# A change to a kernel

A Trainium2 kernel in raw Bass. Each change is traced through the code before it is run; then its result is given, and at the end why.

## The inputs

From the reference program:

~~~python
kernel_name = 'mk_xattn_ffn_d1_seqx_r2_817f7c'
~~~

The reference program's inputs, by name, type and shape:

~~~text
x: float32 [4, 1024, 512]
ctx_1024: float32 [4, 1024, 512]
L0_ffn_W_r: float32 [512, 512]
L0_ffn_W_k: float32 [512, 512]
L0_ffn_W_v: float32 [512, 512]
L0_ffn_mu_r: float32 [512]
L0_ffn_mu_k: float32 [512]
~~~

## The kernel

This version passes the check below. Parts that the changes do not touch are left out, as marked.

~~~python
import concourse.bass as bass
from concourse import mybir
from contextlib import ExitStack
FP32 = mybir.dt.float32
BF16 = mybir.dt.bfloat16
FP16 = mybir.dt.float16
FP8 = mybir.dt.float8e5
FP8E4 = mybir.dt.float8e4
U8 = mybir.dt.uint8
FP32R = mybir.dt.float32r
ALU = mybir.AluOpType
ACT = mybir.ActivationFunctionType
B, N, C = 4, 1024, 512
P = 128
KC = C // P
JT = N // P
SEG, W = P // B, N * B // P
SKEW = 3
LV = SEG // JT
PADR = SKEW * (LV - 1)
ROWS = N + PADR
TB = 64
NT = 1120
NBLK = -(-NT // TB)
LEN = [min(TB, NT - TB * k) for k in range(NBLK)]
RING = 2 * TB
HALF = TB // 2
RAW = 4
RR = 8
BIG = 1e30
GAIN = 2.0**113
INSIDE, BESIDE = 120, 36
SPREAD, DIAG, UP = 2.0**-96, 2.0**-116, 2.0**-100
MAGIC = 12582912.0
NTILE = B * N // P
NIB = N // P
GT = 4
NG = NTILE // GT
FT = 2
FW = FT * P
FG = NTILE // FT
GB = JT // FT
assert NT % 2 == 0 and NT - 3 >= N - 1 + SKEW * (SEG - 1) and NBLK % 2 == 0 and N % TB == 0
MAP_AFTER = {(1, 3): (0, 1), (2, 3): (2,), (3, 3): (3,), (4, 2): (4,), (5, 1): (5,), (5, 3): (6,), (6, 2): (7,),
             (7, 0): (8,), (7, 3): (9,)}
PREP = {10: (7, 6), 11: (5, 4), 12: (3, 2), 13: (1, 0)}
WPREP = {14: range(0, 4), 15: range(4, 8), 16: range(8, 12)}
UC = 2
STAGES = tuple(range(N // P - UC, -1, -UC))
UNITS = [(c, b) for c in STAGES for b in range(B)]
EARLY = len(UNITS) - B
STAGE_BLOCK = [P * c // TB for c in STAGES]
LATER = EARLY - B
UNIT_AT = {STAGE_BLOCK[u // B] - 1 - u % B: u for u in range(LATER)}
UNIT_AT.update({STAGE_BLOCK[u // B] - u % B: u for u in range(LATER + 1, EARLY)})
ENDING = 9
BUILD_AFTER = {0: 1, 2: 2, 6: 3}
EBANK = (2, 3, 6, 7)
def pair(buf, r, lo, hi):
    ring = buf.shape[1]
    r %= ring
    if r == ring - 1:
        return buf[:, ring - 1::-(ring - 1), lo:hi]
    return buf[:, r:r + 2, lo:hi]
def pair_down(buf, r):
    r %= buf.shape[1]
    return buf[:, r:r + 2, W - 1::-1]
def dtw_ffn_kernel(nc, x, ctx_in, w_r, w_k, w_v, mu_r, mu_k, out):
    with ExitStack() as es:
        def sb(name, shape, dt=FP32):
            return es.enter_context(nc.sbuf_tensor(name, shape, dt))
        def sem(name):
            return es.enter_context(nc.semaphore(name))
        d_scr = nc.dram_tensor("d_scratch", (B * ROWS + NT - N, N), FP32, kind="Internal").ap()
        ch_scr = nc.dram_tensor("choice_scratch", (NBLK - 2, P, TB * (W + 1)), BF16, kind="Internal").ap()
        cnt_scr = nc.dram_tensor("count_scratch", (2 * P, NT), FP32, kind="Internal").ap()
        part_scr = nc.dram_tensor("part_scratch", (NIB, P, B, 2, C), FP32R, kind="Internal").ap()
        reg_a = sb("reg_a", [P, KC * B * N])
        with nc.sbuf_tensor("reg_b", [P, 30176], FP32) as reg_b:
            pass
        def operand(name, words):
            return sb(name, [P, words], FP32R)
        with nc.sbuf_tensor("before_halves", [P, 4096], FP32), nc.sbuf_tensor("halves", [P, 8 * C], FP32R) as halves:
            halves = halves.rearrange("p (a q c) -> p a q c", a=4, q=2)
        wT = [operand("w_high_part", 3 * KC * C), operand("w_low_part", 3 * KC * C)]
        slot = [operand("slot0", 4 * UC * C), operand("slot1", 4 * UC * C)]
        xk = [operand("xk_high", KC * FW), operand("xk_low", KC * FW)]
        kact = [operand("kact_high", KC * FW), operand("kact_low", KC * FW)]
        xr = [operand("xr_high", KC * FW), operand("xr_low", KC * FW)]
        sb("above", [P, 30176 - 6 * KC * C - 8 * UC * C - 6 * KC * FW])
        xk, kact, xr = ([t.rearrange("p (k t) -> p k t", k=KC) for t in x] for x in (xk, kact, xr))
        wT = [t.rearrange("p (m k c) -> p m k c", m=3, k=KC) for t in wT]
# ... lines 93 to 101 left out
        magic = sb("magic", [P, 3])
# ... lines 103 to 121 left out
        padm = sb("padm", [P, NT - N], BF16)
# ... lines 123 to 125 left out
        etmp = sb("etmp", [P, 4, C])
        def part(region, at, size, pattern=None, dt=FP32, **dims):
            a = region[:, at:at + size]
            if dt != FP32:
                a = a.bitcast(dt)
            return a.rearrange(pattern, **dims) if pattern else a
        filler = iota1[:, 0:C // 2].bitcast(BF16)
        xnT = part(reg_a, 0, KC * B * N, "p (k t) -> p k t", k=KC)
        acc = part(reg_a, 0, NTILE * C, "p (n c) -> p n c", n=NTILE)
# ... lines 135 to 140 left out
        raw = part(reg_b, 16512, RAW * TB * W // 2, "p (t w) -> p t w", FP16, t=RAW * TB)
        raw_bytes = part(reg_b, 16512, RAW * TB * W // 2, "p (t w z) -> p t w z", FP8, t=RAW * TB, w=W)
        raw_up, raw_leaves = raw_bytes[:, :, :, 0], raw_bytes[:, :, :, 1]
        choice = part(reg_b, 20608, RING * (W + 1) // 2, "p (t w) -> p t w", BF16, t=RING)
# ... lines 145 to 153 left out
        at = 6 * KC * C + 8 * UC * C + 6 * KC * FW
# ... lines 155 to 159 left out
        sig = [etmp[:, 2], etmp[:, 3]]
        sqj = work[:, 0:C]
        dist = work[:, :]
        mix = etmp[:, 0:2, :].rearrange("p a (k t) -> p (a k) t", t=FW)
        ps = [es.enter_context(nc.psum_tensor(f"ps{n}", [P, 512], FP32)) for n in range(8)]
# ... lines 165 to 183 left out
        aa_ready = sem("aa_ready")
        dve_step = sem("dve_step")
        d_in_psum = sem("d_in_psum")
        d_taken = sem("d_taken")
        d_staged = sem("d_staged")
        level_written = [sem(f"level_written{g}") for g in range(JT)]
        level_loaded = [sem(f"level_loaded{g}") for g in range(JT)]
        d_written = [sem(f"d_written{a}") for a in range(4)]
        d_loaded = [sem("d_loaded0"), sem("d_loaded1")]
        late_loaded = sem("late_loaded")
        fwd_block = sem("fwd_block")
        choice_mapped = sem("choice_mapped")
        choice_written = [sem("choice_written0"), sem("choice_written1")]
        choice_loaded = [sem("choice_loaded0"), sem("choice_loaded1")]
        halves_high = sem("halves_high")
        halves_in_psum = sem("halves_in_psum")
        halves_low = sem("halves_low")
        halves_written = [sem(f"halves_written{a}") for a in range(4)]
        w_in_psum = sem("w_in_psum")
        w_high = sem("w_high")
        w_rest = sem("w_rest")
        w_split = sem("w_split")
        bwd_block = sem("bwd_block")
        bwd_half = sem("bwd_half")
        bwd_ending = sem("bwd_ending")
# ... lines 209 to 223 left out
        late_pm_ready = sem("late_pm_ready")
# ... lines 225 to 234 left out
        mix_high = sem("mix_high")
        mix_split = sem("mix_split")
# ... lines 237 to 243 left out
        v_in_psum = sem("v_in_psum")
        rv_ready = sem("rv_ready")
        y_ready = sem("y_ready")
        y_written = sem("y_written")
        x_level = x.rearrange("b (g p) c -> g p b c", p=P)
        x_h = x.rearrange("b (g q p) c -> (b g) p q c", q=GT, p=P)
        out_h = out.rearrange("b (g q p) c -> (b g) p q c", q=FT, p=P)
# ... lines 251 to 253 left out
        TURN_BANK = (4, 5, 7)
        TURN_X = {g: GT * (g + (g > 0)) for g in range(JT)}
        TURN_CTX = {n: GT if n == 0 else GT * (JT + n) for n in range(NIB)}
        JOBS = JT + 2 * B * (NIB - 1)
        def written(n, h, b):
            o = 2 * B * (n - 1) + B * h + b
            return d_written[o % 4], 16 * (o // 4 + 1)
        def skewed(stage, b):
            return bass.AP(cnt_scr.tensor, SEG * b * NT + SKEW * (SEG - 1) + P * STAGES[stage] + 1,
                           [[NT - SKEW, SEG], [P * NT - 1, 2], [1, P * UC]])
        LATE = P + SKEW * SEG // 2
        def rows_needed(k):
            return min((TB * k + LEN[k] - 1) // P, NIB - 1)
        def lanes_from(b, lane, t, lanes, steps):
            q = SEG - 1 - lane
            return bass.AP(d_scr.tensor, (PADR + ROWS * b + t - SKEW * q) * N + W * q,
                           [[SKEW * N - W, lanes], [N, steps], [1, W]])
        block = es.enter_context(nc.Block())
        @block.sync
        def _(sp):
            def load_x(g):
                sp.dma_start(xs[g], x_level[g]).then_inc(x_loaded[g], 16)
            def load_ctx(n):
                if n >= 2:
                    sp.wait_ge(turned_in_psum, TURN_CTX[n - 2] + B)
                    sp.wait_ge(aa_ready, B * (n - 1))
                sp.dma_start(ctxn[n % 2], ctx_h[n]).then_inc(ctx_loaded[n % 2], 16)
            def load_level(g):
                sp.wait_ge(level_written[g], 16)
                for k in range(2):
                    t = max(TB * k, SKEW * LV * g)
                    if t >= TB * (k + 1):
                        continue
                    first = k == 0 or t > TB
                    for b in range(B):
                        lane = SEG - LV * (g + 1)
                        sp.dma_start(dring[SEG * b + lane:SEG * b + lane + LV, k, t - TB * k:TB, 0:W],
                                     lanes_from(b, lane, t, LV, TB * (k + 1) - t))\
                          .then_inc(level_loaded[g] if first else d_loaded[1], 16)
            load_x(0)
            load_ctx(0)
# ... lines 295 to 309 left out
            for k in range(2, NBLK):
# ... lines 311 to 323 left out
                else:
                    for b in range(B):
                        sp.wait_ge(*written(n, 0, b))
                        sp.wait_ge(*written(n, 1, b))
                        sp.dma_start(dring[SEG * b:SEG * b + SEG, k % 2, 0:LEN[k], 0:W],
                                     lanes_from(b, 0, TB * k, SEG, LEN[k])).then_inc(d_loaded[k % 2], 16)
                while at < min(NIB - 1, n + 3):
                    at += 1
# ... lines 332 to 345 left out
            for g in range(NG):
                sp.dma_start(acc[:, GT * g:GT * g + GT], x_h[g]).then_inc(x_again[g], 16)
            def load_choice(k):
                sp.dma_start(choice[:, TB * (k % 2):TB * (k % 2) + TB, :].rearrange("p t w -> p (t w)"), ch_scr[k])\
                  .then_inc(choice_loaded[k % 2], 16)
            sp.wait_ge(choice_written[0], 16 * (NBLK // 2 - 1))
            sp.wait_ge(choice_written[1], 16 * (NBLK // 2 - 1))
            sp.wait_ge(fwd_block, NBLK + 1)
            for k in reversed(range(NBLK)):
                i = NBLK - 1 - k
                sp.wait_ge(bwd_block, i + 1)
                if k >= 2:
                    load_choice(k - 2)
                sp.wait_ge(cnt_rounded, i + 1)
                sp.dma_start(cnt_h[:, :, TB * k:TB * k + LEN[k]], cnt[:, k % 2, :, 0:LEN[k]])\
                  .then_inc(cnt_written[k % 2], 16)
                if k in STAGE_BLOCK:
                    stage = STAGE_BLOCK.index(k)
                    sp.wait_ge(cnt_written[1], 16 * (i // 2 + 1))
                    sp.wait_ge(cnt_written[0], 16 * ((i + 1) // 2))
                    if stage:
                        sp.wait_ge(path_in_psum, stage)
                    for b in range(B if stage < len(STAGES) - 1 else B // 2):
                        sp.dma_start(cun[SEG * b:SEG * b + SEG], skewed(stage, b)).then_inc(cun_loaded, 16)
            for g in range(FG):
                sp.wait_ge(y_ready, FT * (g + 1))
                sp.dma_start(out_h[g], acc[:, FT * g:FT * g + FT]).then_inc(y_written, 16)
            sp.wait_ge(y_written, 16 * FG)
        @block.gpsimd
        def _(pool):
            steps = [0]
            def after(ins):
                steps[0] += 1
                ins.then_inc(pool_chain, 1)
                pool.wait_ge(pool_chain, steps[0])
            after(pool.memset(ident[:, :], 0.0))
            after(pool.affine_select(out=ident[:, :], in_=ident[:, :], compare_op=ALU.not_equal, fill=1.0,
                                     base=0, pattern=[[-1, P]], channel_multiplier=1))
            after(pool.iota(iota1[:, :], pattern=[[1, N]], base=1, channel_multiplier=0,
                            allow_small_or_imprecise_dtypes=True))
            after(pool.memset(tiny[:, :], 1e-34))
            after(pool.memset(one[:, :], 1.0))
            after(pool.tensor_copy(identw[:, :], ident[:, :]))
            after(pool.memset(sel[:, :, :], 1.0))
            after(pool.affine_select(out=sel[:, :, :], in_=sel[:, :, :], compare_op=ALU.is_ge, fill=0.0,
                                     base=0, pattern=[[-3, B], [0, P]], channel_multiplier=1))
            after(pool.affine_select(out=sel[:, :, :], in_=sel[:, :, :], compare_op=ALU.is_ge, fill=0.0,
                                     base=2, pattern=[[3, B], [0, P]], channel_multiplier=-1))
            pool.memset(eps[:, :], 1e-5).then_inc(const_ready, 1)
            after(pool.memset(dring[:, :, :, :], 0.0))
# ... lines 396 to 398 left out
            pool.dma_start(d_scr[B * ROWS:B * ROWS + NT - N].rearrange("i c -> (i c)").rearrange("(p c) -> p c", p=P),
                           dring[:, 0, 0:(NT - N) * N // P // W, 0:W]).then_inc(pad_written, 16)
            after(pool.memset(rrow[:, :, :], BIG))
            for b in range(B):
# ... lines 403 to 421 left out
            for g in range(JT):
# ... lines 423 to 429 left out
                after(pool.tensor_copy(bs[:, a, :, 1], bbr[:, a]))
                after(pool.tensor_tensor(bs[:, a, :, 2], bbr[:, a], bs[:, a, :, 1], ALU.subtract))
                pool.sem_inc(bs_ready, 1)
            pool.wait_ge(turned_in_psum, TURN_X[5] + GT)
            after(pool.memset(part(reg_b, 22720, 2 * pitch), 0.0))
            after(pool.memset(beside[:, :, 1], BESIDE))
            r = NT % RING
            after(pool.memset(ring[:, r, 1:W + 2], GAIN))
            for b in range(B):
                q = ring[SEG * b:SEG * b + SEG, r, W + 1:W + 2]
                after(pool.affine_select(out=q, in_=q, compare_op=ALU.not_equal, fill=-GAIN, base=1 - SEG,
                                         pattern=[[0, 1]], channel_multiplier=1))
            after(pool.memset(choice[:, :, W:W + 1], 0.0))
            pool.sem_inc(zero_ready, 1)
            def load_parts(u):
                c, b = UNITS[u]
                if u >= EARLY + 2:
                    pool.wait_ge(exp_in_psum, JT * (u - EARLY - 1))
                elif u >= 2:
                    pool.wait_ge(early_in_psum, JT * (u - 1))
                pool.dma_start(parts[u % 2], part_scr[c:c + UC, :, b].rearrange("i p q c -> p i q c"))\
                  .then_inc(parts_loaded[u % 2], 16)
            for a in range(4):
                pool.wait_ge(halves_written[a], 16 * NIB)
            pool.wait_ge(fwd_block, NBLK + 1)
            pool.wait_ge(choice_mapped, NBLK - 2)
            load_parts(0)
            load_parts(1)
            for u in range(EARLY):
                if u >= 1:
                    load_parts(u + 1)
                if u % B == B - 1 and u < LATER:
                    pool.wait_ge(cun_loaded, 16 * B * (u // B + 2))
                tile = JT * UNITS[u][1]
                for h in range(2):
                    if u < B:
                        pool.wait_ge(x_again[tile // GT + h], 16)
                    pool.wait_ge(early_taken, JT * u + 4 * h + 4)
                    if u:
                        pool.wait_ge(early_added[h], 16 * u)
                    pool.dma_start(acc[:, tile + 4 * h:tile + 4 * h + 4], estage[h],
                                   accum_op=ALU.add).then_inc(early_added[h], 16)
            load_parts(EARLY + 1)
            def low_mix(g, m, dst):
                for h in range(2):
                    n = 4 * g + 2 * m + h
                    pool.wait_ge(mix_high, n + 1)
                    pool.tensor_tensor(dst[1][:, 2 * h:2 * h + 2], mix[:, 2 * h:2 * h + 2],
                                       dst[0][:, 2 * h:2 * h + 2].bitcast(FP32), ALU.subtract).then_inc(mix_split, 1)
            low_mix(0, 0, xk)
            low_mix(0, 1, xr)
            for g in range(FG):
                for h in range(2):
                    n = 2 * g + h
                    pool.wait_ge(k_high, n + 1)
                    pool.tensor_tensor(kact[1][:, 2 * h:2 * h + 2], krelu[h].rearrange("p (k t) -> p k t", t=FW),
                                       kact[0][:, 2 * h:2 * h + 2].bitcast(FP32), ALU.subtract).then_inc(k_ready, 1)
                if g + 1 < FG:
                    low_mix(g + 1, 0, xk)
                    low_mix(g + 1, 1, xr)
                if g in (2, 6):
                    load_parts(EARLY + 2 + g // 4)
        @block.scalar
        def _(act):
            def first_deviation(g):
                act.wait_ge(stats_ready, g + 1)
                if g >= 4:
                    act.wait_ge(xn_ready, GT * (g - 3))
                act.activation(sd[:, g % 4], mv[:, g % 4, :, 1], ACT.Sqrt, bias=eps[:, 0:1]).then_inc(sd_ready, 1)
            def take_turned(q, dst):
                act.wait_ge(turned_in_psum, q + 1)
                act.activation(dst, ps[TURN_BANK[q % 3]][:, :].rearrange("p (k t) -> p k t", k=KC), ACT.Copy)\
                   .then_inc(turned, 1)
            def row_squares(n):
                act.wait_ge(ctx_loaded[n % 2], 16 * (n // 2 + 1))
                if n >= 2:
                    act.wait_ge(d_taken, JT + 2 * B * (n - 2))
                for b in range(B):
                    if B * n + b:
                        act.wait_ge(aa_ready, B * n + b)
                    act.activation(sqj, ctxn[n % 2][:, b], ACT.Square, accum_out=aa[:, n % 2, b:b + 1])\
                        .then_inc(aa_ready, 1)
            def take_level(g):
                for b in range(B):
                    take_turned(TURN_X[g] + b, xnT[:, :, N * b + P * g:N * b + P * g + P])
            def take_rows(n):
                if n >= 2:
                    act.wait_ge(d_in_psum, JT + 2 * B * (n - 2))
                for b in range(B):
                    take_turned(TURN_CTX[n] + b, ctxT[n % 2][:, :, P * b:P * b + P])
            def column_terms(g):
                act.wait_ge(bbt_in_psum, g + 1)
                act.activation(bbT[:, P * g:P * g + P], ps[6][0:3 * B, 0:P], ACT.Copy, scale=-0.5).then_inc(bbt_ready, 1)
            def level_out(g):
                if g >= 2:
# ... lines 525 to 532 left out
                act.wait_ge(d_taken, g + 1)
                act.activation(dst, dst, ACT.Sqrt, bias=tiny[:, 0:1]).then_inc(d_staged, 1)
                act.wait_ge(d_staged, g + 1)
                act.dma_start(d_h[PADR:PADR + P, :, P * g:P * g + P], dst.rearrange("p (b c) -> p b c", b=B))\
                   .then_inc(level_written[g], 16)
            def distances_out(n, h, b):
                o = 2 * B * (n - 1) + B * h + b
                if o < 4:
                    act.wait_ge(level_written[JT - 2 + o // 2], 16)
                else:
                    act.wait_ge(d_written[o % 4], 16 * (o // 4))
                act.wait_ge(aa_ready, B * (n + 1))
                dst = dstage[:, o % 4]
                act.wait_ge(d_in_psum, JT + o + 1)
                act.activation(dst, ps[(JT + o) % 4][:, :], ACT.Relu, bias=aa[:, n % 2, b:b + 1], scale=-2.0)\
                   .then_inc(d_taken, 1)
                act.wait_ge(d_taken, JT + o + 1)
                act.activation(dst, dst, ACT.Sqrt, bias=tiny[:, 0:1]).then_inc(d_staged, 1)
                act.wait_ge(d_staged, JT + o + 1)
                act.dma_start(d_h[PADR + P * n:PADR + P * n + P, b, C * h:C * h + C], dst)\
                   .then_inc(d_written[o % 4], 16)
            def map_choices(k):
                act.wait_ge(fwd_block, k + 2)
                if k >= 2:
                    act.wait_ge(choice_written[k % 2], 16 * (k // 2))
                act.activation(choice[:, TB * (k % 2):TB * (k % 2) + LEN[k], 0:W],
                               raw[:, TB * (k % RAW):TB * (k % RAW) + LEN[k], :], ACT.Relu, bias=magic[:, 2:3],
                               scale=SPREAD).then_inc(choice_mapped, 1)
                if k < NBLK - 2:
                    act.wait_ge(choice_mapped, k + 1)
                    act.dma_start(ch_scr[k], choice[:, TB * (k % 2):TB * (k % 2) + TB, :]
                                  .rearrange("p t w -> p (t w)")).then_inc(choice_written[k % 2], 16)
            act.wait_ge(const_ready, 1)
            act.activation(minus[:, :], ident[:, :], ACT.Copy, scale=-1.0).then_inc(minus_ready, 1)
            first_deviation(0)
            first_deviation(1)
            take_level(0)
            first_deviation(2)
            take_rows(0)
# ... lines 572 to 595 left out
            def split_rows(c):
# ... lines 597 to 599 left out
                for b in range(B):
                    if q >= B:
                        act.wait_ge(halves_written[b], 16 * (q // B))
                    act.activation(halves[:, b, 0], ctxn[c % 2][:, b], ACT.Copy).then_inc(halves_high, 1)
                for b in range(B):
                    act.wait_ge(halves_in_psum, q + b + 1)
                    act.activation(halves[:, b, 1], ps[6 + b % 2][:, :], ACT.Copy).then_inc(halves_low, 1)
                    act.wait_ge(halves_low, q + b + 1)
                    act.dma_start(part_scr[c, :, b].bitcast(FP32), halves[:, b].bitcast(FP32)).then_inc(halves_written[b], 16)
            def split_weights(n):
                at = (slice(None), n // KC, slice(None), slice(P * (n % KC), P * (n % KC) + P))
                bank = ps[6 + n % 2][:, :].rearrange("p (k t) -> p k t", k=KC)
                act.wait_ge(w_in_psum, n + 1)
                act.activation(wT[0][at], bank, ACT.Copy).then_inc(w_high, 1)
                act.wait_ge(w_rest, n + 1)
                act.activation(wT[1][at], bank, ACT.Copy).then_inc(w_split, 1)
            for k in range(10, NBLK):
                for c in PREP.get(k, ()):
# ... lines 618 to 625 left out
            def after(ins):
                steps[0] += 1
                ins.then_inc(dist_step, 1)
                act.wait_ge(dist_step, steps[0])
            def path_part(u, i, step):
                b = u % B
                if step == 0:
                    after(act.activation(dist, iota1[:, :], ACT.Abs, bias=path[:, 0, i, b:b + 1], scale=2.0))
                elif step == 1:
                    after(act.activation(dist, dist, ACT.Relu, bias=path[:, 1, i, b:b + 1]))
                else:
                    act.activation(pm[u % 2][:, i], dist, ACT.Relu, bias=one[:, 0:1], scale=-1.0).then_inc(pm_ready, 1)
                    act.wait_ge(pm_ready, UC * u + i + 1)
            def take_early(u, m):
                q = JT * u + m
                if u and m % 4 == 0:
                    act.wait_ge(early_added[m // 4], 16 * u)
                act.wait_ge(early_in_psum, q + 1)
                act.activation(estage[m // 4][:, m % 4], ps[EBANK[m % 4]][:, :], ACT.Copy).then_inc(early_taken, 1)
            for k in reversed(range(NBLK)):
# ... lines 646 to 652 left out
                m = n if k else HALF
                act.activation(hist[:, k % 2, 0:m], ring_bytes[:, at:at + m, 1:W + 1], ACT.Copy).then_inc(hist_ready, 1)
                u = UNIT_AT.get(k)
                more = u is not None and u % B < B - 1
# ... lines 657 to 664 left out
                act.activation(cmid[:, :, 0:n], ps[k % 2][:, 0:2 * n].rearrange("p (t q) -> p q t", q=2), ACT.Identity,
                               bias=magic[:, 0:1], scale=1.0 / INSIDE).then_inc(cnt_taken, 1)
                if i >= 2:
                    act.wait_ge(cnt_written[k % 2], 16 * (i // 2))
# ... lines 669 to 691 left out
            for a in range(2):
                act.wait_ge(cnt_written[a], 16 * (NBLK // 2))
            act.wait_ge(path_in_psum, len(STAGES) - 1)
            for b in range(B // 2, B):
                act.dma_start(cun[SEG * b:SEG * b + SEG], skewed(len(STAGES) - 1, b)).then_inc(cun_loaded, 16)
            def deviation(g):
                act.wait_ge(stats2_ready, g + 1)
                if g >= 2:
                    act.wait_ge(xn2_ready, FT * (g - 1))
                act.activation(sd[:, g % 4, 0:FT], mv[:, g % 4, 0:FT, 1], ACT.Sqrt, bias=eps[:, 0:1])\
                    .then_inc(sd2_ready, 1)
            def take_transposes(g):
                act.wait_ge(border_ready, g + 1)
                for n in range(FT * g, FT * g + FT):
                    act.wait_ge(t2_in_psum, n + 1)
                    act.activation(xT[:, :, 1 + P * (n % FT):1 + P * (n % FT) + P],
                                   ps[2 + n % 2][:, :].rearrange("p (k t) -> p k t", k=KC), ACT.Copy)\
                       .then_inc(t2_ready, 1)
            def high_mix(g, m, dst):
                if g:
                    act.wait_ge(r_in_psum if m else k_in_psum, FT * g)
                for h in range(2):
                    n = 4 * g + 2 * m + h
                    act.wait_ge(mix_ready, 2 * (n + 1))
                    act.activation(dst[0][:, 2 * h:2 * h + 2], mix[:, 2 * h:2 * h + 2], ACT.Copy).then_inc(mix_high, 1)
            def sigmoid(n):
                act.wait_ge(r_in_psum, n + 1)
                if n >= 2:
                    act.wait_ge(y_ready, n - 1)
                act.activation(sig[n % 2], ps[6][:, :], ACT.Sigmoid).then_inc(sig_ready, 1)
            deviation(0)
            take_transposes(0)
# ... lines 724 to 726 left out
            for g in range(FG):
                for h in range(2):
                    n = 2 * g + h
                    act.wait_ge(k_in_psum, n + 1)
                    if g:
                        act.wait_ge(k_ready, n - 1)
                    act.activation(krelu[h], ps[4 + h][:, :], ACT.Relu).then_inc(k_relu_done, 1)
                    act.wait_ge(k_relu_done, n + 1)
                    act.activation(krelu[h], krelu[h], ACT.Square).then_inc(k_squared, 1)
                    act.wait_ge(k_squared, n + 1)
                    if g:
                        act.wait_ge(v_in_psum, FT * g)
                    act.activation(kact[0][:, 2 * h:2 * h + 2], krelu[h].rearrange("p (k t) -> p k t", t=FW), ACT.Copy)\
                       .then_inc(k_high, 1)
# ... lines 741 to 750 left out
        def _(pe):
            def busy(n, bank):
                for _ in range(n):
                    pe.matmul(ps[bank][:, :], identw[:, :], filler, start=True, stop=True)
            def turn(q, src):
                if q >= 3:
                    pe.wait_ge(turned, q - 2)
                for k in range(KC):
                    last = pe.transpose(ps[TURN_BANK[q % 3]][:, P * k:P * k + P], src[:, P * k:P * k + P], ident[:, :])
                last.then_inc(turned_in_psum, 1)
            def turn_level(g, tiles):
                for b in tiles:
                    pe.wait_ge(xn_ready, GT * g + b + 1)
                    turn(TURN_X[g] + b, xs[g][:, b])
            def turn_rows(n):
                pe.wait_ge(ctx_loaded[n % 2], 16 * (n // 2 + 1))
                for b in range(B):
                    turn(TURN_CTX[n] + b, ctxn[n % 2][:, b])
            def level_terms(g):
                pe.wait_ge(bs_ready, g + 1)
                if g:
                    pe.wait_ge(bbt_ready, g)
                pe.matmul(ps[6][0:3 * B, 0:P], bs[:, g % 2].rearrange("p b j -> p (b j)"), identw[:, :], start=True, stop=True)\
                  .then_inc(bbt_in_psum, 1)
            def level_distances(g, batches):
                pe.wait_ge(turned, max(TURN_X[g], TURN_CTX[0]) + B)
                if g >= 4:
                    pe.wait_ge(d_taken, g - 3)
# ... lines 779 to 788 left out
            def distances(n, h, b):
                q = JT + 2 * B * (n - 1) + B * h + b
                pe.wait_ge(d_taken, q - 3)
                for k in range(KC):
                    pe.matmul(ps[q % 4][:, :], ctxT[n % 2][:, k, P * b:P * b + P],
                              xnT[:, k, N * b + C * h:N * b + C * h + C], start=(k == 0), stop=False)
                pe.matmul(ps[q % 4][:, :], sel[:, b, :], bbT[:, C * h:C * h + C], start=False, stop=True)\
                  .then_inc(d_in_psum, 1)
# ... lines 797 to 843 left out
            def row_counts(stage):
                pe.wait_ge(cun_loaded, 16 * B * (stage + 1))
                if stage:
                    pe.wait_ge(dist_step, 4 * B * (stage - 1) * UC // 2 + stage)
                for q in range(2):
                    for i in range(UC):
# ... lines 850 to 857 left out
            def early_expand(u):
                c, b = UNITS[u]
                pe.wait_ge(pm_ready, UC * (u + 1))
                pe.wait_ge(parts_loaded[u % 2], 16 * (u // 2 + 1))
                for m in range(JT):
# ... lines 863 to 873 left out
            for k in reversed(range(NBLK)):
# ... lines 875 to 877 left out
                for lo, hi in ((0, n),) if k else ((HALF, TB), (0, HALF)):
# ... lines 879 to 887 left out
                    for j in range(W):
                        cells = hist[:, k % 2, lo:hi, j].unsqueeze(2).broadcast_to([P, hi - lo, 2])
                        last = pe.matmul(sums, identb[:, :], cells, start=False, stop=(j == W - 1))
                last.then_inc(cnt_in_psum, 1)
# ... lines 892 to 897 left out
            busy(16, 5)
            row_counts(len(STAGES) - 1)
            busy(8, 5)
            def expand(g):
                b = g // GB
                u = EARLY + b
                pe.wait_ge(parts_loaded[u % 2], 16 * (u // 2 + 1))
                for n in range(FT * g, FT * g + FT):
                    if n >= 2:
                        pe.wait_ge(xmid_ready, n - 1)
                    j = P * (n % JT)
                    for i in range(UC):
                        pe.wait_ge(late_pm_ready, UC * (b + (n >= 2 * FT)) + i + 1)
                        for h in range(2):
                            last = pe.matmul(ps[n % 2][:, :], pm[u % 2][:, i, j:j + P], parts[u % 2][:, i, h],
                                             start=(i == 0 and h == 0), stop=(i == UC - 1 and h == 1))
                    last.then_inc(exp_in_psum, 1)
            def transposes(g):
                for n in range(FT * g, FT * g + FT):
                    pe.wait_ge(xn2_ready, n + 1)
                    if n >= 2:
                        pe.wait_ge(t2_ready, n - 1)
                    for k in range(KC):
                        last = pe.transpose(ps[2 + n % 2][:, P * k:P * k + P], xn2[:, n % FT, P * k:P * k + P],
                                            ident[:, :])
                    last.then_inc(t2_in_psum, 1)
            def product(dst, a, at_a, b, at_b):
                terms = [(i, j, c) for c in range(KC) for i, j in ((0, 0), (0, 1), (1, 0))]
                for i, j, c in terms:
                    last = pe.matmul(dst, a[i][at_a(c)], b[j][at_b(c)], start=((i, j, c) == terms[0]),
                                     stop=((i, j, c) == terms[-1]))
                return last
            every = slice(None)
            pe.wait_ge(cnt_rounded, NBLK)
            pe.wait_ge(early_taken, JT * EARLY)
            pe.wait_ge(path_ready, 1)
# ... lines 934 to 939 left out
            for g in range(FG):
                pe.wait_ge(mix_split, 4 * g + 2)
                for h in range(2):
                    if g:
                        pe.wait_ge(k_relu_done, 2 * (g - 1) + h + 1)
                    for q in range(2):
                        m = P * (2 * h + q)
                        last = product(ps[4 + h][:, FW * q:FW * q + FW], wT, lambda c: (every, 1, c, slice(m, m + P)),
                                       xk, lambda c: (every, c))
                    last.then_inc(k_in_psum, 1)
                if g + 1 < FG:
                    transposes(g + 1)
                if g + 2 < FG:
                    expand(g + 2)
                pe.wait_ge(mix_split, 4 * g + 4)
                for n in range(FT * g, FT * g + FT):
                    t = P * (n % FT)
                    if n:
                        pe.wait_ge(sig_ready, n)
                    product(ps[6][:, :], xr, lambda c: (every, c, slice(t, t + P)),
                            wT, lambda c: (every, 0, c)).then_inc(r_in_psum, 1)
                    pe.wait_ge(k_ready, 2 * (g + 1))
                    if n:
                        pe.wait_ge(rv_ready, n)
                    product(ps[7][:, :], kact, lambda c: (every, c, slice(t, t + P)),
                            wT, lambda c: (every, 2, c)).then_inc(v_in_psum, 1)
        @block.vector
        def _(dve):
            steps = [0]
            def after(ins):
                steps[0] += 1
                ins.then_inc(dve_step, 1)
                dve.wait_ge(dve_step, steps[0])
            def stats(src, g, tiles, ready):
                for q in range(tiles):
                    last = dve.bn_stats(stat[:, q], src[:, q])
                after(last)
                for q in range(tiles):
                    last = dve.bn_aggr(mv[:, g % 4, q], stat[:, q])
                after(last)
                dve.sem_inc(ready, 1)
            def normalise(dst, src, g, tiles, sd_sem, ready):
                dve.wait_ge(sd_sem, g + 1)
                after(dve.reciprocal(rstd[:, g % 4, 0:tiles], sd[:, g % 4, 0:tiles]))
                for q in range(tiles):
                    dve.tensor_scalar(dst[:, q], src[:, q], mv[:, g % 4, q, 0:1], rstd[:, g % 4, q:q + 1],
                                      ALU.subtract, ALU.mult).then_inc(ready, 1)
            def split_squares(g):
                a = g % 2
                col = bb[:, GT * g:GT * g + GT]
                after(dve.tensor_tensor(bbq[:, a], rstd[:, g % 4], rstd[:, g % 4], ALU.mult))
                dve.scalar_tensor_tensor(col, mv[:, g % 4, :, 1], float(C), bbq[:, a], ALU.mult, ALU.mult)\
                   .then_inc(bb_ready, 1)
# ... lines 993 to 1001 left out
            dve.wait_ge(mu_loaded, 32)
            after(dve.tensor_scalar(omu[:, :, :], mu[:, :, :], -1.0, 1.0, ALU.mult, ALU.add))
            dve.wait_ge(zero_ready, 1)
            dve.sem_clear(dve_step)
            for t in range(NT):
                r = t % RR
                k = t // TB
                if t % (SKEW * LV) == 0 and t // (SKEW * LV) < JT:
                    dve.wait_ge(level_loaded[t // (SKEW * LV)], 16 * B)
                if t == TB:
                    dve.wait_ge(d_loaded[1], 16 * B * -(-TB // (SKEW * LV)))
                elif t % TB == 0 and k >= 2:
                    dve.wait_ge(d_loaded[k % 2], 16 * B * (k // 2 + (k % 2 * -(-TB // (SKEW * LV)) or 1)))
                if t == LATE:
                    dve.wait_ge(late_loaded, 16 * B)
                if t:
                    dve.wait_ge(dve_step, 4 * t - 1)
                if t % TB == 2 and k >= RAW:
                    dve.wait_ge(choice_mapped, k - RAW + 1)
                if t % TB == 3:
                    dve.sem_inc(fwd_block, 1)
                dve.tensor_tensor(mrow[:, r, 0:W], rrow[:, (r - 1) % RR, 1:W + 1], rrow[:, (r - 1) % RR, 0:W],
                                  ALU.min).then_inc(dve_step, 1)
                dve.stream_shuffle(rrow[:, (r + 2) % RR, 0:1], rrow[:, (r - 1) % RR, W + 1:W + 2],
                                   list(range(1, SEG)) + [0]).then_inc(dve_step, 1)
                dve.wait_ge(dve_step, 4 * t + 1)
                dve.tensor_tensor_scan(rrow[:, r, 1:W + 2], mrow[:, r, :], dring[:, k % 2, t % TB, :],
                                       rrow[:, r, 0:1], ALU.min, ALU.add).then_inc(dve_step, 1)
                if t % 2 == 0:
                    dve.tensor_tensor(pair_down(raw_up, t - 2), pair(rrow, r - 3, 1, W + 1),
                                      pair(rrow, r - 3, 0, W), ALU.is_lt, saturate=False).then_inc(dve_step, 1)
                else:
                    dve.tensor_tensor(pair_down(raw_leaves, t - 3), pair(mrow, r - 3, 0, W),
                                      pair(rrow, r - 3, 0, W), ALU.is_le, saturate=False).then_inc(dve_step, 1)
            dve.wait_ge(dve_step, 4 * NT)
            dve.sem_inc(fwd_block, 1)
            dve.sem_clear(dve_step)
            for a in range(2):
                k = NBLK - 2 + a
                rows = choice[:, TB * a:TB * a + LEN[k], 0:W]
                dve.wait_ge(choice_mapped, k + 1)
                dve.tensor_tensor(rows, rows, padm[:, TB * a:TB * a + LEN[k]].unsqueeze(2).broadcast_to([P, LEN[k], W]),
                                  ALU.max).then_inc(dve_step, 1)
            dve.wait_ge(dve_step, 2)
            dve.wait_ge(zero_ready, 2)
            dve.sem_clear(dve_step)
            for t in reversed(range(NT)):
                k, i = t // TB, NT - 1 - t
                if i:
                    dve.wait_ge(dve_step, 2 * i - 1)
                if i and t % TB == TB - 1:
                    if k < NBLK - 2:
                        dve.wait_ge(choice_loaded[k % 2], 16 * ((NBLK - 1 - k) // 2))
                    dve.sem_inc(bwd_block, 1)
                if t == HALF - 1:
                    dve.sem_inc(bwd_half, 1)
                if t == ENDING:
                    dve.sem_inc(bwd_ending, 1)
                if t % TB == TB - 1 and k < NBLK - 2:
                    dve.wait_ge(hist_ready, NBLK - 2 - k)
                dve.tensor_tensor_scan(ring_out[:, t % RING, 1:W + 2], choice[:, t % RING, :],
                                       ring[:, (t + 1) % RING, 1:W + 2], ring[:, (t + 1) % RING, 0:1],
                                       ALU.max, ALU.mult).then_inc(dve_step, 1)
                dve.stream_shuffle(ring[:, (t - 1) % RING, 0:1], ring[:, (t + 1) % RING, W + 1:W + 2],
                                   [SEG - 1] + list(range(SEG - 1))).then_inc(dve_step, 1)
            dve.wait_ge(dve_step, 2 * NT)
            dve.sem_inc(bwd_block, 1)
            dve.sem_clear(dve_step)
            steps[0] = 0
            dve.wait_ge(path_in_psum, len(STAGES))
            dve.wait_ge(pm_ready, UC * EARLY)
            after(dve.tensor_copy(path[:, :, :, :],
                                  ps[4][:, 0:2 * UC * B].rearrange("p (q i b) -> p q i b", q=2, i=UC)))
            dve.sem_inc(path_ready, 1)
            built = [0]
            def build(b, lo, hi):
                if b < 2:
                    dve.wait_ge(early_in_psum, JT * (EARLY + b - 1))
                else:
                    dve.wait_ge(exp_in_psum, JT * (b - 1))
                for i in range(UC):
                    if built[0]:
                        dve.wait_ge(late_pm_ready, built[0])
                    built[0] += 1
                    after(dve.tensor_scalar(tpre[:, lo:hi], iota1[:, lo:hi], path[:, 1, i, b:b + 1], None, ALU.is_ge))
                    dve.scalar_tensor_tensor(pm[(EARLY + b) % 2][:, i, lo:hi], iota1[:, lo:hi], path[:, 0, i, b:b + 1],
                                             tpre[:, lo:hi], ALU.is_le, ALU.mult).then_inc(late_pm_ready, 1)
            def mid(g):
                if g % GB == 0:
                    for h in range(2):
                        dve.wait_ge(early_added[h], 16 * (EARLY - B + g // GB + 1))
                for n in range(FT * g, FT * g + FT):
                    dve.wait_ge(exp_in_psum, n + 1)
                    dve.tensor_tensor(acc[:, n], acc[:, n], ps[n % 2][:, :], ALU.add)\
                       .then_inc(xmid_ready, 1)
                dve.wait_ge(xmid_ready, FT * (g + 1))
                stats(acc[:, FT * g:FT * g + FT], g, FT, stats2_ready)
            def mid_norm(g):
                if g == 0:
                    for h in range(2):
                        dve.wait_ge(early_added[h], 16 * EARLY)
                if g:
                    dve.wait_ge(t2_in_psum, FT * g)
                normalise(xn2, acc[:, FT * g:FT * g + FT], g, FT, sd2_ready, xn2_ready)
            def border(g):
                if g % GB == 0:
                    after(dve.memset(xT[:, :, 0:1], 0.0))
                else:
                    after(dve.tensor_copy(xT[:, :, 0:1], xT[:, :, FW:FW + 1]))
                dve.sem_inc(border_ready, 1)
            def token_shift(g, k):
                m = 1 - k
                dve.wait_ge(t2_ready, FT * (g + 1))
                if 2 * g + k:
                    dve.wait_ge(mix_split, 4 * g + 2 * k)
                for c in range(KC):
                    dve.tensor_scalar(mix[:, c], xT[:, c, 0:FW], omu[:, m, c:c + 1], None, ALU.mult)\
                       .then_inc(mix_half, 1)
                for c in range(KC):
                    dve.wait_ge(mix_half, KC * (2 * g + k) + c + 1)
                    dve.scalar_tensor_tensor(mix[:, c], xT[:, c, 1:FW + 1], mu[:, m, c:c + 1], mix[:, c],
                                             ALU.mult, ALU.add).then_inc(mix_ready, 1)
                dve.wait_ge(mix_ready, KC * (2 * g + k + 1))
            def output(n):
                dve.wait_ge(sig_ready, n + 1)
                dve.wait_ge(v_in_psum, n + 1)
                dve.tensor_tensor(sig[n % 2], ps[7][:, :], sig[n % 2], ALU.mult).then_inc(rv_ready, 1)
                dve.wait_ge(rv_ready, n + 1)
                dve.tensor_tensor(acc[:, n], acc[:, n], sig[n % 2], ALU.add).then_inc(y_ready, 1)
            build(0, 0, 2 * FW)
            mid(0)
            mid_norm(0)
            border(0)
            token_shift(0, 0)
            token_shift(0, 1)
            border(1)
            mid(1)
            mid_norm(1)
            build(0, 2 * FW, N)
            for g in range(FG):
                if g + 1 < FG:
                    token_shift(g + 1, 0)
                if g + 2 < FG:
                    mid(g + 2)
                output(FT * g)
                if g + 2 < FG:
                    mid_norm(g + 2)
                if g + 1 < FG:
                    token_shift(g + 1, 1)
                if g + 2 < FG:
                    border(g + 2)
                output(FT * g + 1)
                if g in BUILD_AFTER:
                    build(BUILD_AFTER[g], 0, N)
_INS = ["x", "ctx_1024", "L0_ffn_W_r", "L0_ffn_W_k", "L0_ffn_W_v", "L0_ffn_mu_r", "L0_ffn_mu_k"]
def kernel(**inputs):
# ... lines 1158 to 1163 left out
    for name in _INS:
        a = _np.ascontiguousarray(inputs[name])
        arrays[f"in_{name}"] = a
        args.append(nc.dram_tensor(f"in_{name}", a.shape, _mybir.dt.from_np(a.dtype), kind="ExternalInput").ap())
    out = nc.dram_tensor("out_y", (4, 1024, 512), _mybir.dt.float32, kind="ExternalOutput").ap()
# ... lines 1169 to 1171 left out
~~~

## The check

Each version is built for the chip and then run in the instruction-level simulator with its race detector on. The run must end, and the outputs must be finite and agree with the reference within bounds. A version can fail by a data race, a semaphore race, a deadlock, NaN or inf, wrong values, a read of memory that it has not written, or a refusal by the build. The simulator fills memory that was never written with NaN and refuses most reads of bytes that still belong to an earlier tile.

## Change 1, to the kernel above

~~~diff
--- before.py
+++ after.py
@@ -25,6 +25,7 @@
 LEN = [min(TB, NT - TB * k) for k in range(NBLK)]
 RING = 2 * TB
 HALF = TB // 2
+TIP = 8
 RAW = 4
 RR = 8
 BIG = 1e30
@@ -193,6 +194,9 @@
         late_loaded = sem("late_loaded")
         fwd_block = sem("fwd_block")
         choice_mapped = sem("choice_mapped")
+        fwd_tip = sem("fwd_tip")
+        tip_below = sem("tip_below")
+        padded = sem("padded")
         choice_written = [sem("choice_written0"), sem("choice_written1")]
         choice_loaded = [sem("choice_loaded0"), sem("choice_loaded1")]
         halves_high = sem("halves_high")
@@ -367,10 +371,14 @@
                         sp.wait_ge(path_in_psum, stage)
                     for b in range(B if stage < len(STAGES) - 1 else B // 2):
                         sp.dma_start(cun[SEG * b:SEG * b + SEG], skewed(stage, b)).then_inc(cun_loaded, 16)
-            for g in range(FG):
+            for g in range(FG - 1):
                 sp.wait_ge(y_ready, FT * (g + 1))
                 sp.dma_start(out_h[g], acc[:, FT * g:FT * g + FT]).then_inc(y_written, 16)
-            sp.wait_ge(y_written, 16 * FG)
+            for q, lo, hi in ((0, 0, C), (1, 0, C // 2), (1, C // 2, C)):
+                n = NTILE - FT + q
+                sp.wait_ge(y_ready, n + 1 + (lo > 0))
+                sp.dma_start(out_h[FG - 1, :, q, lo:hi], acc[:, n, lo:hi]).then_inc(y_written, 16)
+            sp.wait_ge(y_written, 16 * (FG + 2))
         @block.gpsimd
         def _(pool):
             steps = [0]
@@ -449,6 +457,11 @@
                     pool.wait_ge(early_in_psum, JT * (u - 1))
                 pool.dma_start(parts[u % 2], part_scr[c:c + UC, :, b].rearrange("i p q c -> p i q c"))\
                   .then_inc(parts_loaded[u % 2], 16)
+            for lo, hi, signal, count in ((0, TB, choice_mapped, NBLK - 1), (TB, TB + LEN[-1] - TIP, tip_below, 1)):
+                rows = choice[:, lo:hi, 0:W]
+                pool.wait_ge(signal, count)
+                pool.tensor_tensor(rows, rows, padm[:, lo:hi].unsqueeze(2).broadcast_to([P, hi - lo, W]),
+                                   ALU.max).then_inc(padded, 1)
             for a in range(4):
                 pool.wait_ge(halves_written[a], 16 * NIB)
             pool.wait_ge(fwd_block, NBLK + 1)
@@ -470,13 +483,13 @@
                     pool.dma_start(acc[:, tile + 4 * h:tile + 4 * h + 4], estage[h],
                                    accum_op=ALU.add).then_inc(early_added[h], 16)
             load_parts(EARLY + 1)
-            def low_mix(g, m, dst):
-                for h in range(2):
+            def low_mix(g, m, dst, halves=range(2)):
+                for h in halves:
                     n = 4 * g + 2 * m + h
                     pool.wait_ge(mix_high, n + 1)
                     pool.tensor_tensor(dst[1][:, 2 * h:2 * h + 2], mix[:, 2 * h:2 * h + 2],
                                        dst[0][:, 2 * h:2 * h + 2].bitcast(FP32), ALU.subtract).then_inc(mix_split, 1)
-            low_mix(0, 0, xk)
+            low_mix(0, 0, xk, range(1))
             low_mix(0, 1, xr)
             for g in range(FG):
                 for h in range(2):
@@ -552,11 +565,18 @@
                 act.dma_start(d_h[PADR + P * n:PADR + P * n + P, b, C * h:C * h + C], dst)\
                    .then_inc(d_written[o % 4], 16)
             def map_choices(k):
+                lo = 0
+                if k == NBLK - 1:
+                    lo = LEN[k] - TIP
+                    act.wait_ge(fwd_tip, 1)
+                    act.activation(choice[:, TB * (k % 2):TB * (k % 2) + lo, 0:W],
+                                   raw[:, TB * (k % RAW):TB * (k % RAW) + lo, :], ACT.Relu, bias=magic[:, 2:3],
+                                   scale=SPREAD).then_inc(tip_below, 1)
                 act.wait_ge(fwd_block, k + 2)
                 if k >= 2:
                     act.wait_ge(choice_written[k % 2], 16 * (k // 2))
-                act.activation(choice[:, TB * (k % 2):TB * (k % 2) + LEN[k], 0:W],
-                               raw[:, TB * (k % RAW):TB * (k % RAW) + LEN[k], :], ACT.Relu, bias=magic[:, 2:3],
+                act.activation(choice[:, TB * (k % 2) + lo:TB * (k % 2) + LEN[k], 0:W],
+                               raw[:, TB * (k % RAW) + lo:TB * (k % RAW) + LEN[k], :], ACT.Relu, bias=magic[:, 2:3],
                                scale=SPREAD).then_inc(choice_mapped, 1)
                 if k < NBLK - 2:
                     act.wait_ge(choice_mapped, k + 1)
@@ -907,7 +927,7 @@
                         pe.wait_ge(xmid_ready, n - 1)
                     j = P * (n % JT)
                     for i in range(UC):
-                        pe.wait_ge(late_pm_ready, UC * (b + (n >= 2 * FT)) + i + 1)
+                        pe.wait_ge(late_pm_ready, UC * (b + (n >= FT) + (n >= 2 * FT)) + i + 1)
                         for h in range(2):
                             last = pe.matmul(ps[n % 2][:, :], pm[u % 2][:, i, j:j + P], parts[u % 2][:, i, h],
                                              start=(i == 0 and h == 0), stop=(i == UC - 1 and h == 1))
@@ -961,8 +981,9 @@
                     pe.wait_ge(k_ready, 2 * (g + 1))
                     if n:
                         pe.wait_ge(rv_ready, n)
-                    product(ps[7][:, :], kact, lambda c: (every, c, slice(t, t + P)),
-                            wT, lambda c: (every, 2, c)).then_inc(v_in_psum, 1)
+                    for lo, hi in ((0, C),) if n < NTILE - 1 else ((0, C // 2), (C // 2, C)):
+                        product(ps[7][:, lo:hi], kact, lambda c: (every, c, slice(t, t + P)),
+                                wT, lambda c: (every, 2, c, slice(lo, hi))).then_inc(v_in_psum, 1)
         @block.vector
         def _(dve):
             steps = [0]
@@ -1020,6 +1041,8 @@
                     dve.wait_ge(choice_mapped, k - RAW + 1)
                 if t % TB == 3:
                     dve.sem_inc(fwd_block, 1)
+                if t == NT - TIP + 3:
+                    dve.sem_inc(fwd_tip, 1)
                 dve.tensor_tensor(mrow[:, r, 0:W], rrow[:, (r - 1) % RR, 1:W + 1], rrow[:, (r - 1) % RR, 0:W],
                                   ALU.min).then_inc(dve_step, 1)
                 dve.stream_shuffle(rrow[:, (r + 2) % RR, 0:1], rrow[:, (r - 1) % RR, W + 1:W + 2],
@@ -1036,13 +1059,12 @@
             dve.wait_ge(dve_step, 4 * NT)
             dve.sem_inc(fwd_block, 1)
             dve.sem_clear(dve_step)
-            for a in range(2):
-                k = NBLK - 2 + a
-                rows = choice[:, TB * a:TB * a + LEN[k], 0:W]
-                dve.wait_ge(choice_mapped, k + 1)
-                dve.tensor_tensor(rows, rows, padm[:, TB * a:TB * a + LEN[k]].unsqueeze(2).broadcast_to([P, LEN[k], W]),
-                                  ALU.max).then_inc(dve_step, 1)
-            dve.wait_ge(dve_step, 2)
+            at = TB * ((NBLK - 1) % 2) + LEN[-1] - TIP
+            rows = choice[:, at:at + TIP, 0:W]
+            dve.wait_ge(choice_mapped, NBLK)
+            dve.tensor_tensor(rows, rows, padm[:, NT - N - TIP:NT - N].unsqueeze(2).broadcast_to([P, TIP, W]),
+                              ALU.max).then_inc(dve_step, 1)
+            dve.wait_ge(dve_step, 1)
             dve.wait_ge(zero_ready, 2)
             dve.sem_clear(dve_step)
             for t in reversed(range(NT)):
@@ -1057,6 +1079,8 @@
                     dve.sem_inc(bwd_half, 1)
                 if t == ENDING:
                     dve.sem_inc(bwd_ending, 1)
+                if t == NT - TIP - 1:
+                    dve.wait_ge(padded, 2)
                 if t % TB == TB - 1 and k < NBLK - 2:
                     dve.wait_ge(hist_ready, NBLK - 2 - k)
                 dve.tensor_tensor_scan(ring_out[:, t % RING, 1:W + 2], choice[:, t % RING, :],
@@ -1124,15 +1148,19 @@
                 dve.wait_ge(mix_ready, KC * (2 * g + k + 1))
             def output(n):
                 dve.wait_ge(sig_ready, n + 1)
-                dve.wait_ge(v_in_psum, n + 1)
-                dve.tensor_tensor(sig[n % 2], ps[7][:, :], sig[n % 2], ALU.mult).then_inc(rv_ready, 1)
-                dve.wait_ge(rv_ready, n + 1)
-                dve.tensor_tensor(acc[:, n], acc[:, n], sig[n % 2], ALU.add).then_inc(y_ready, 1)
-            build(0, 0, 2 * FW)
+                for q, (lo, hi) in enumerate(((0, C),) if n < NTILE - 1 else ((0, C // 2), (C // 2, C))):
+                    dve.wait_ge(v_in_psum, n + q + 1)
+                    dve.tensor_tensor(sig[n % 2][:, lo:hi], ps[7][:, lo:hi], sig[n % 2][:, lo:hi], ALU.mult).then_inc(rv_ready, 1)
+                    dve.wait_ge(rv_ready, n + q + 1)
+                    dve.tensor_tensor(acc[:, n, lo:hi], acc[:, n, lo:hi], sig[n % 2][:, lo:hi], ALU.add).then_inc(y_ready, 1)
+            build(0, 0, FW)
             mid(0)
             mid_norm(0)
             border(0)
+            build(0, FW, 2 * FW)
             token_shift(0, 0)
+            dve.wait_ge(mix_high, 2)
+            dve.tensor_tensor(xk[1][:, 2:4], mix[:, 2:4], xk[0][:, 2:4].bitcast(FP32), ALU.subtract).then_inc(mix_split, 1)
             token_shift(0, 1)
             border(1)
             mid(1)
~~~

### Trace

1. The hunks, in order.
- Constant `TIP = 8`.
- New semaphores `fwd_tip`, `tip_below`, `padded`.
- SP output: FG-1 whole stores, then three for the last group; `y_ready`, `y_written`.
- Pool: two `tensor_tensor` max over `choice` and `padm`, each incrementing `padded`.
- Pool `low_mix(0, 0, xk)` keeps only h=0.
- ACT `map_choices`: block 17 split at row 24.
- PE `expand`: new `late_pm_ready` count.
- PE last v product in two column halves of `ps[7]`.
- DVE: `fwd_tip` increment, tip-only padding, wait on `padded`.
- DVE `output` halves for the last tile; `build(0, ...)` in three pieces; one DVE subtract into `xk[1]` with `mix_split`.

2. Numbers: NT=1120, TB=64, NBLK=18, LEN[17]=32, RING=128. W=32, NTILE=32, FT=2, FG=16, FW=256, C=512, UC=2.

3. Do the SP counts close? `y_ready` reaches 31 after tile 30, then 32 and 33 from the two halves of tile 31. SP waits for 31 (q=0), 32 (lo=0) and 33 (lo=256). The stores number 15+3=18, and the final wait is 16*(16+2)=288. `out_h[15, :, q, lo:hi]` is [128, width], the shape of `acc[:, n, lo:hi]`. The counts agree.

4. Padding ranges. Block 16 fills ring rows 0..63 and block 17 rows 64..95, and `padm` has 96 columns. Pool takes 0:64 and 64:88. DVE takes `at` = 64+32-8 = 88, rows 88:96, with `padm[:, 88:96]`. All 96 rows are covered once. Pool accesses only SBUF here, with equal BF16 shapes. Backward t=1119..1112 reads rows 95..88; t=1111 reads row 87, and `if t == NT - TIP - 1` is t=1111, where `padded` must be 2. The removed wait for `choice_mapped` 17 is implied by 18. The padding itself is ordered against the maps and the backward scan.

5. Is `raw` ready at `fwd_tip`? The increment comes at t=1115, after `dve_step` >= 4459. Rows 1110 and 1111 get `raw_up` at t=1112 and `raw_leaves` at t=1113, whose counts end at 4456. ACT reads ring rows 64..87, which are t=1088..1111. The DVE writes still in flight start at row 1112, ring row 88. The source side is ordered.

6. The destination of the early map. The new activation for k=17 writes `choice[:, 64:88, 0:W]` after only `act.wait_ge(fwd_tip, 1)`. The line `act.wait_ge(choice_written[k % 2], 16 * (k // 2))`, here `choice_written[1]` >= 128, now comes after it. Who else uses rows 64..127? Block 15's map wrote them, and `act.dma_start(ch_scr[k], choice[:, TB * (k % 2):...])` for k=15 reads all of rows 64..127, incrementing `choice_written[1]` from 112 to 128. The map for k=15 waited only for 112, and k=16 waits for `choice_written[0]` >= 128, which covers even blocks only.

7. Could another path order that DMA read before the write? `fwd_tip` comes from DVE. DVE's forward waits are `level_loaded`, `d_loaded`, `late_loaded`, `dve_step` and `choice_mapped`; `choice_mapped` follows the ACT map, not the DMA. In the printed SP lines `choice_written` is waited on only before the backward phase, after the forward loads. Issue order on ACT does not help, since the Trainium skill's DMA page says only the full semaphore count shows that a transfer has finished. In the printed code nothing orders the store of block 15 before the overwrite of rows 64..87. In time the store was issued a full block earlier and probably has landed, but a detector that works from synchronisation would report it. Some lines of the ACT forward loop (618-625) are left out, so a stray wait cannot be excluded.

8. `mix_split` now has two producers. Pool gives one for h=0, and DVE one after `mix_high` >= 2. Can the xr increments stand in for either? They need `mix_high` >= 3, hence `mix_ready` from `token_shift(0, 1)`, which first waits for `mix_split` >= 2. PE's wait for 2 therefore means exactly those two increments. DVE reads `mix[:, 2:4]` after `mix_ready` 4, and ACT wrote `xk[0][:, 2:4]` under `mix_high` 2. `xk[1]` occupies words 21504..22528 of the region, over `choice`, whose loads and last scans DVE has already waited for. This hunk is sound.

9. `build` counts: 0:FW gives 2, FW:2FW gives 4, 2FW:N gives 6, and `build(1)` gives 8. `expand` waits 1,2 for n=0,1; 3,4 for n=2,3; 5,6 for n=4..7; 7,8 for n=8..15. Each column range is covered. The second piece follows `border(0)`, and none of `mid(0)`, `mid_norm(0)` or `border(0)` needs PE tiles 2 or 3, so no cycle arises. `tpre` is guarded by the wait on `built[0]`.

10. The last v product, n=31. Before it PE waits `rv_ready` >= 31. It then runs `product(ps[7][:, 0:256], ...)` with 12 matmuls and `v_in_psum` to 32, and goes directly to `product(ps[7][:, 256:512], ...)`, another 12 matmuls, with `v_in_psum` to 33. No wait stands between the two halves. `start=True` of the second half clears bits of the whole bank, but the first half's sum is complete and its data stays.

11. What does DVE do meanwhile? `output(31)` with q=0 waits `v_in_psum` >= 32 and runs `dve.tensor_tensor(sig[1][:, 0:256], ps[7][:, 0:256], ...)`. Nothing on PE waits for `rv_ready` 32 before writing columns 256:512 of the same bank, on all 128 partitions. The columns are disjoint, but the Trainium skill's PSUM page says a TensorE write and a VectorE read of one bank and quadrant at the same time raise `PSUM_COLLISION` even at disjoint columns, and that guarding must go by bank. Twelve matmuls are still to run when the DVE read becomes ready, so overlap is the expected schedule; only a late sigmoid could delay DVE past them. `sig_ready` 32 depends on `r_in_psum` 32, issued before the first half, so it is likely to have arrived.

12. Weighing. Counts, shapes and waits for progress close, and values would probably be right. Two unordered conflicts remain: the early map overwriting `choice` rows 64..87 against block 15's store, and PE writing bank 7 while DVE reads it. The first comes earlier in the run; the second overlaps on the natural schedule. Both belong to the same class, so the forecast is a data race.

Verdict before the run: it fails with a data race (chance of passing: 10 in 100).

### Result

The version was refused by the build.

~~~text
AssertionError: tensor_tensor on nc.gpsimd: max with in0 dt.bfloat16, in1 dt.bfloat16 and out dt.bfloat16 has no Pool-engine datapath: with a floating-point out the Pool engine runs only pow, or add, subtract and mult on floating-point inputs (neuron-cc: NCC_IBIR766 "the Pool engine only supports pow/add/subtract/mult for float TensorTensor", or NCC_IXCG966 / NCC_IXCG083 when in0 is a 32- or 64-bit integer); use nc.vector.tensor_tensor
  line 1197, in kernel: dtw_ffn_kernel(nc, *args, out)
  line 382, in dtw_ffn_kernel: @block.gpsimd
  line 463, in _: pool.tensor_tensor(rows, rows, padm[:, lo:hi].unsqueeze(2).broadcast_to([P, hi - lo, W]),
~~~

## Trying a fix

The build refuses `pool.tensor_tensor(rows, rows, padm[...], ALU.max)`. Both inputs and the output are bfloat16, and with a floating-point output a Pool `tensor_tensor` runs only pow, add, subtract and mult. The change set this off by moving the padding maximum from `dve` to `pool`; step 4 checked ranges, shapes and memory, but not the operation. The other printed Pool `tensor_tensor` calls use subtract. The maximum must run on an engine that has it, over rows 0:64 and 64:88. The vector block, beside the tip's own maximum, keeps the early map and the split. An add there would rest on the unprinted contents of `padm`. The patch also mends two conflicts that the refusal hid: the late `choice_written` wait (steps 6 and 7) and bank 7 shared by both halves (steps 10 and 11).

~~~diff
--- before.py
+++ after.py
@@ -458,9 +458,4 @@
                 pool.dma_start(parts[u % 2], part_scr[c:c + UC, :, b].rearrange("i p q c -> p i q c"))\
                   .then_inc(parts_loaded[u % 2], 16)
-            for lo, hi, signal, count in ((0, TB, choice_mapped, NBLK - 1), (TB, TB + LEN[-1] - TIP, tip_below, 1)):
-                rows = choice[:, lo:hi, 0:W]
-                pool.wait_ge(signal, count)
-                pool.tensor_tensor(rows, rows, padm[:, lo:hi].unsqueeze(2).broadcast_to([P, hi - lo, W]),
-                                   ALU.max).then_inc(padded, 1)
             for a in range(4):
                 pool.wait_ge(halves_written[a], 16 * NIB)
@@ -566,4 +561,6 @@
                    .then_inc(d_written[o % 4], 16)
             def map_choices(k):
+                if k >= 2:
+                    act.wait_ge(choice_written[k % 2], 16 * (k // 2))
                 lo = 0
                 if k == NBLK - 1:
@@ -574,6 +571,4 @@
                                    scale=SPREAD).then_inc(tip_below, 1)
                 act.wait_ge(fwd_block, k + 2)
-                if k >= 2:
-                    act.wait_ge(choice_written[k % 2], 16 * (k // 2))
                 act.activation(choice[:, TB * (k % 2) + lo:TB * (k % 2) + LEN[k], 0:W],
                                raw[:, TB * (k % RAW) + lo:TB * (k % RAW) + LEN[k], :], ACT.Relu, bias=magic[:, 2:3],
@@ -983,5 +978,5 @@
                         pe.wait_ge(rv_ready, n)
                     for lo, hi in ((0, C),) if n < NTILE - 1 else ((0, C // 2), (C // 2, C)):
-                        product(ps[7][:, lo:hi], kact, lambda c: (every, c, slice(t, t + P)),
+                        product(ps[5 if lo else 7][:, lo:hi], kact, lambda c: (every, c, slice(t, t + P)),
                                 wT, lambda c: (every, 2, c, slice(lo, hi))).then_inc(v_in_psum, 1)
         @block.vector
@@ -1060,4 +1055,9 @@
             dve.sem_inc(fwd_block, 1)
             dve.sem_clear(dve_step)
+            for lo, hi, signal, count in ((0, TB, choice_mapped, NBLK - 1), (TB, TB + LEN[-1] - TIP, tip_below, 1)):
+                rows = choice[:, lo:hi, 0:W]
+                dve.wait_ge(signal, count)
+                dve.tensor_tensor(rows, rows, padm[:, lo:hi].unsqueeze(2).broadcast_to([P, hi - lo, W]),
+                                  ALU.max).then_inc(padded, 1)
             at = TB * ((NBLK - 1) % 2) + LEN[-1] - TIP
             rows = choice[:, at:at + TIP, 0:W]
@@ -1151,5 +1151,5 @@
                 for q, (lo, hi) in enumerate(((0, C),) if n < NTILE - 1 else ((0, C // 2), (C // 2, C))):
                     dve.wait_ge(v_in_psum, n + q + 1)
-                    dve.tensor_tensor(sig[n % 2][:, lo:hi], ps[7][:, lo:hi], sig[n % 2][:, lo:hi], ALU.mult).then_inc(rv_ready, 1)
+                    dve.tensor_tensor(sig[n % 2][:, lo:hi], ps[5 if lo else 7][:, lo:hi], sig[n % 2][:, lo:hi], ALU.mult).then_inc(rv_ready, 1)
                     dve.wait_ge(rv_ready, n + q + 1)
                     dve.tensor_tensor(acc[:, n, lo:hi], acc[:, n, lo:hi], sig[n % 2][:, lo:hi], ALU.add).then_inc(y_ready, 1)
~~~

The vector engine ran this bfloat16 maximum before the change. `padded` still reaches 2 before row 87 is scanned, and the tip keeps its own count. The early map now waits for block 15's store, 128 on `choice_written[1]`. Bank 5 is free for the second half: `k_ready` at 32 follows its last `Relu` read. The remaining risk is an order hidden in left-out lines or another race in the rebuilt `mix_split` and `build` paths; passing is likely. Chance of passing: 80 in 100.

The patched version passed the check.

The run confirms that the maximum builds on the vector engine and that the combined patch passes; the patched version was not run on a chip. The patch cures the refusal. It gives up Pool's share of the padding, and with it that overlap; the early map, the split tip and the halved last product stay. The moved `choice_written` wait and bank 5 were not tested alone, so neither is proven needed.

## Why change 1 failed

The rule comes from the build message: a Pool `tensor_tensor` with a floating-point output has a short list of operations, and maximum is not among them. The builder asserts at the first such call, while it traces the Pool block, so no schedule or race is examined. Before the change this padding stood in the vector block, where the maximum of the same two bfloat16 tensors passed the check.

On a chip. The build refuses this version, so no program exists and nothing reaches a chip.

The trace in hindsight. Step 4 went wrong. It closed legality with "Pool accesses only SBUF here, with equal BF16 shapes", as if memory space and shape settled it. The printed code gave a warning: each other printed Pool `tensor_tensor` is `ALU.subtract`, and the maximum stood on `dve` in the passing kernel.

Steps 6 and 7 (the early map over block 15's store) and step 11 (bank 7 written by PE while DVE reads it) were not run in this version, as the build stopped first. The patched version mends both places together with the refusal, so its pass neither confirms nor refutes these findings. Step 12 forecast a data race and left out a refusal by the build, which comes before any race. The counts in steps 3 and 8 hold on recounting.

To carry over. When a change moves an elementwise instruction to another engine, check the operation together with its dtypes against what that engine can execute, besides memory space and shapes. On Pool, a `tensor_tensor` with a floating-point output is limited to pow, or to add, subtract and mult on floating-point inputs, so a maximum with bfloat16 operands and output is refused.
